# Deeper rotation of the attention key buffers (KD), from four to eight, with a separate count for the XG query buffers

A Trainium2 kernel in raw Bass, reviewed for correctness before it was run.

## The reference

~~~python
import numpy as np
import jax
import jax.numpy as jnp
def _softmax(x, axis=-1):
    return jax.nn.softmax(x, axis=axis)
def _gelu(x):
    return jax.nn.gelu(x, approximate=True)
def _silu(x):
    return jax.nn.silu(x)
def _sigmoid(x):
    return jax.nn.sigmoid(x)
def _layernorm(x, axis=-1, eps=1e-05):
    m = jnp.mean(x, axis=axis, keepdims=True)
    v = jnp.var(x, axis=axis, keepdims=True)
    return (x - m) / jnp.sqrt(v + eps)
def _scatter_add(tgt, idx, src, axis=0):
    return tgt.at[idx].add(src)
def _segment_sum(src, seg, n):
    return jax.ops.segment_sum(src, seg, n)
kernel_name = 'mk_flamingo_gated_d2_seqx_r8_c0b0f7'
def setup_inputs(seed: int=0):
    np.random.seed(seed)
    _w = jnp.asarray
    def _rec_inputs():
        import jax
        import jax.numpy as jnp
        _rk = jax.random.key(seed)
        x = 7.22e-05 + 1 * jax.random.normal(jax.random.fold_in(_rk, 1), (64, 64, 256), jnp.float32)
        _lenS = 64 - jax.random.randint(jax.random.fold_in(_rk, 7), (64,), 0, max(1, 64 // 4) + 1, jnp.int32)
        _lenS2 = 64 - jax.random.randint(jax.random.fold_in(_rk, 8), (64,), 0, max(1, 64 // 4) + 1, jnp.int32)
        _ctx_512P = jax.random.normal(jax.random.fold_in(_rk, 11), (64, 16, 64), jnp.float32)
        _ctx_512c = jax.random.dirichlet(jax.random.fold_in(_rk, 511), 0.3 * jnp.ones((16,), jnp.float32), (64, 64))
        _ctx_512t = jnp.einsum('bsk,bkd->bsd', _ctx_512c, _ctx_512P)
        _ctx_512t = _ctx_512t * jax.lax.rsqrt(jnp.mean(jnp.square(_ctx_512t)) + 1e-12) * 0.953939
        ctx_512 = -0.000514642 + 1.00011 * (_ctx_512t + 0.3 * jax.random.normal(jax.random.fold_in(_rk, 611), (64, 64, 64), jnp.float32))
        _g = jax.random.normal(jax.random.fold_in(_rk, 9001), (2, 2), jnp.float32)
        _g = jnp.sign(_g) * jnp.maximum(jnp.abs(_g), 1.0) + (_g == 0) * 1.0
        g_xattn = _g[0]
        g_ffn = _g[1]
        return (x, ctx_512, g_xattn, g_ffn)
    x, ctx_512, g_xattn, g_ffn = _rec_inputs()
    def _L0_xattn_setup():
        import jax, jax.numpy as jnp
        import numpy as np
        B, S, E = (2, 256, 256)
        QH, KVH = (32, 8)
        D = E // QH
        G = QH // KVH
        DROPOUT = 1.0
        key = jax.random.key(seed)
        k1, k2, k3 = jax.random.split(key, 3)
        q = jax.random.normal(k1, (B, S, E), dtype=jnp.float32)
        k = jax.random.normal(k2, (B, S, E // G), dtype=jnp.float32)
        v = jax.random.normal(k3, (B, S, E // G), dtype=jnp.float32)
        return {'q': q, 'k': k, 'v': v}
    _L0_xattn_all = _L0_xattn_setup()
    _L0_xattn_in = {k: v for k, v in _L0_xattn_all.items() if k in ()}
    del _L0_xattn_all
    def _L0_ffn_setup():
        import jax, jax.numpy as jnp
        import numpy as np
        H = 256
        E = 64
        I = 64
        SI = 64
        TOP_K = 8
        B, T = (2, 64)
        key = jax.random.key(seed)
        ks = jax.random.split(key, 8)
        s = 0.02
        return {'h': jax.random.normal(ks[0], (B, T, H), jnp.float32), 'gate_w': jax.random.normal(ks[1], (E, H), jnp.float32) * s, 'gu_w': jax.random.normal(ks[2], (E, 2 * I, H), jnp.float32) * s, 'dp_w': jax.random.normal(ks[3], (E, H, I), jnp.float32) * s, 'sh_gate_w': jax.random.normal(ks[4], (SI, H), jnp.float32) * s, 'sh_up_w': jax.random.normal(ks[5], (SI, H), jnp.float32) * s, 'sh_down_w': jax.random.normal(ks[6], (H, SI), jnp.float32) * s, 'sh_gate1_w': jax.random.normal(ks[7], (1, H), jnp.float32) * s}
    _L0_ffn_all = _L0_ffn_setup()
    _L0_ffn_in = {k: v for k, v in _L0_ffn_all.items() if k in ('gate_w', 'gu_w', 'dp_w', 'sh_gate_w', 'sh_up_w', 'sh_down_w', 'sh_gate1_w')}
    del _L0_ffn_all
    def _L1_xattn_setup():
        import jax, jax.numpy as jnp
        import numpy as np
        import math
        D_MODEL = 256
        N_HEADS = 16
        N_GROUPS = 4
        HEADS_PER_GROUP = N_HEADS // N_GROUPS
        HEAD_DIM = D_MODEL // N_HEADS
        B, S = (2, 256)
        key = jax.random.key(seed)
        k1, k2, k3, k4, k5 = jax.random.split(key, 5)
        q = jax.random.normal(k1, (B, S, D_MODEL), dtype=jnp.float32)
        k = jax.random.normal(k2, (B, S, N_GROUPS * HEAD_DIM), dtype=jnp.float32)
        v = jax.random.normal(k3, (B, S, N_GROUPS * HEAD_DIM), dtype=jnp.float32)
        lim = 1.0 / math.sqrt(D_MODEL)
        Wc = jax.random.uniform(k4, (D_MODEL, D_MODEL), minval=-lim, maxval=lim, dtype=jnp.float32)
        bc = jax.random.uniform(k5, (D_MODEL,), minval=-lim, maxval=lim, dtype=jnp.float32)
        return {'q': q, 'k': k, 'v': v, 'Wc': Wc, 'bc': bc}
    _L1_xattn_all = _L1_xattn_setup()
    _L1_xattn_in = {k: v for k, v in _L1_xattn_all.items() if k in ('Wc', 'bc')}
    del _L1_xattn_all
    def _L1_ffn_setup():
        import jax, jax.numpy as jnp
        import numpy as np
        FP8_MAX = 448.0
        def _fp8_matmul(x2d, w):
            scale_x = jnp.maximum(jnp.max(jnp.abs(x2d)) / FP8_MAX, 1e-06)
            scale_w = jnp.maximum(jnp.max(jnp.abs(w)) / FP8_MAX, 1e-06)
            x8 = (x2d / scale_x).astype(jnp.float8_e4m3fn)
            w8 = (w / scale_w).astype(jnp.float8_e4m3fn)
            out = jnp.matmul(x8.astype(x2d.dtype), w8.astype(x2d.dtype).T)
            return out * (scale_x * scale_w)
        key = jax.random.key(seed)
        k1, k2, k3 = jax.random.split(key, 3)
        dim = 256
        B, S = (4, 256)
        x = jax.random.normal(k1, (B, S, dim), dtype=jnp.float32)
        std = 0.5 * dim ** (-0.5)
        w_fc = jax.random.normal(k2, (4 * dim, dim), dtype=jnp.float32) * std
        w_proj = jax.random.normal(k3, (dim, 4 * dim), dtype=jnp.float32) * std
        return {'x': x, 'w_fc': w_fc, 'w_proj': w_proj}
    _L1_ffn_all = _L1_ffn_setup()
    _L1_ffn_in = {k: v for k, v in _L1_ffn_all.items() if k in ('w_fc', 'w_proj')}
    del _L1_ffn_all
    return {'x': x, 'ctx_512': ctx_512, 'g_xattn': g_xattn, 'g_ffn': g_ffn, 'L0_ffn_gate_w': _L0_ffn_in['gate_w'], 'L0_ffn_gu_w': _L0_ffn_in['gu_w'], 'L0_ffn_dp_w': _L0_ffn_in['dp_w'], 'L0_ffn_sh_gate_w': _L0_ffn_in['sh_gate_w'], 'L0_ffn_sh_up_w': _L0_ffn_in['sh_up_w'], 'L0_ffn_sh_down_w': _L0_ffn_in['sh_down_w'], 'L0_ffn_sh_gate1_w': _L0_ffn_in['sh_gate1_w'], 'L1_xattn_Wc': _L1_xattn_in['Wc'], 'L1_xattn_bc': _L1_xattn_in['bc'], 'L1_ffn_w_fc': _L1_ffn_in['w_fc'], 'L1_ffn_w_proj': _L1_ffn_in['w_proj']}
def reference(x, ctx_512, g_xattn, g_ffn, L0_ffn_gate_w, L0_ffn_gu_w, L0_ffn_dp_w, L0_ffn_sh_gate_w, L0_ffn_sh_up_w, L0_ffn_sh_down_w, L0_ffn_sh_gate1_w, L1_xattn_Wc, L1_xattn_bc, L1_ffn_w_fc, L1_ffn_w_proj):
    import jax
    import jax.numpy as jnp
    def _L0_xattn_ref(q, k, v):
        import jax, jax.numpy as jnp
        import numpy as np
        B, S, E = (2, 256, 256)
        QH, KVH = (32, 8)
        D = E // QH
        G = QH // KVH
        DROPOUT = 1.0
        b, s, _ = q.shape
        qh = q.reshape(b, s, KVH, G, D).transpose(0, 2, 3, 1, 4)
        kh = k.reshape(b, s, KVH, D).transpose(0, 2, 1, 3)
        vh = v.reshape(b, s, KVH, D).transpose(0, 2, 1, 3)
        scale = 1.0 / jnp.sqrt(jnp.float32(D))
        scores = jnp.einsum('bkgsd,bktd->bkgst', qh, kh) * scale
        attn = jax.nn.softmax(scores, axis=-1) / DROPOUT
        out = jnp.einsum('bkgst,bktd->bkgsd', attn, vh)
        return out.transpose(0, 3, 1, 2, 4).reshape(b, s, E)
    def _L0_ffn_ref(h, gate_w, gu_w, dp_w, sh_gate_w, sh_up_w, sh_down_w, sh_gate1_w):
        import jax, jax.numpy as jnp
        import numpy as np
        H = 256
        E = 64
        I = 64
        SI = 64
        TOP_K = 8
        B, T = (2, 64)
        Bb, Tt, Hh = h.shape
        x = h.reshape(Bb * Tt, Hh)
        N = x.shape[0]
        logits = x @ gate_w.T
        topv, topi = jax.lax.top_k(logits, TOP_K)
        rw = jax.nn.softmax(topv.astype(jnp.float32), axis=-1).astype(x.dtype)
        W = jnp.zeros((N, E), x.dtype).at[jnp.arange(N)[:, None], topi].set(rw)
        gu = jnp.einsum('nh,eih->nei', x, gu_w)
        gate, up = (gu[..., :I], gu[..., I:])
        inter = jax.nn.silu(gate) * up
        inter_w = inter * W[:, :, None]
        out = jnp.einsum('nei,ehi->nh', inter_w, dp_w)
        sh_inter = jax.nn.silu(x @ sh_gate_w.T) * (x @ sh_up_w.T)
        sh_out = sh_inter @ sh_down_w.T
        sh_g = jax.nn.sigmoid(x @ sh_gate1_w.T)
        out = out + sh_g * sh_out
        return out.reshape(Bb, Tt, Hh)
    def _L1_xattn_ref(q, k, v, Wc, bc):
        import jax, jax.numpy as jnp
        import numpy as np
        import math
        D_MODEL = 256
        N_HEADS = 16
        N_GROUPS = 4
        HEADS_PER_GROUP = N_HEADS // N_GROUPS
        HEAD_DIM = D_MODEL // N_HEADS
        B, S = (2, 256)
        b, s, _ = q.shape
        qh = q.reshape(b, s, N_GROUPS, HEADS_PER_GROUP, HEAD_DIM).transpose(0, 2, 3, 1, 4)
        kh = k.reshape(b, s, N_GROUPS, HEAD_DIM).transpose(0, 2, 1, 3)
        vh = v.reshape(b, s, N_GROUPS, HEAD_DIM).transpose(0, 2, 1, 3)
        scale = 1.0 / math.sqrt(HEAD_DIM)
        scores = jnp.einsum('bghsd,bgtd->bghst', qh, kh) * scale
        probs = jax.nn.softmax(scores, axis=-1)
        out = jnp.einsum('bghst,bgtd->bghsd', probs, vh)
        out = out.transpose(0, 3, 1, 2, 4).reshape(b, s, D_MODEL)
        return out @ Wc.T + bc
    def _L1_ffn_ref(x, w_fc, w_proj):
        import jax, jax.numpy as jnp
        import numpy as np
        FP8_MAX = 448.0
        def _fp8_matmul(x2d, w):
            scale_x = jnp.maximum(jnp.max(jnp.abs(x2d)) / FP8_MAX, 1e-06)
            scale_w = jnp.maximum(jnp.max(jnp.abs(w)) / FP8_MAX, 1e-06)
            x8 = (x2d / scale_x).astype(jnp.float8_e4m3fn)
            w8 = (w / scale_w).astype(jnp.float8_e4m3fn)
            out = jnp.matmul(x8.astype(x2d.dtype), w8.astype(x2d.dtype).T)
            return out * (scale_x * scale_w)
        shape = x.shape
        x2d = x.reshape(-1, shape[-1])
        h = _fp8_matmul(x2d, w_fc)
        h = jnp.square(jax.nn.relu(h))
        out = _fp8_matmul(h, w_proj)
        return out.reshape(*shape[:-1], -1)
    x = x + jnp.tanh(g_xattn[0]) * _L0_xattn_ref(_layernorm(x, axis=-1), ctx_512, ctx_512)
    x = x + jnp.tanh(g_ffn[0]) * _L0_ffn_ref(_layernorm(x, axis=-1), L0_ffn_gate_w, L0_ffn_gu_w, L0_ffn_dp_w, L0_ffn_sh_gate_w, L0_ffn_sh_up_w, L0_ffn_sh_down_w, L0_ffn_sh_gate1_w)
    x = x + jnp.tanh(g_xattn[1]) * _L1_xattn_ref(_layernorm(x, axis=-1), ctx_512, ctx_512, L1_xattn_Wc, L1_xattn_bc)
    x = x + jnp.tanh(g_ffn[1]) * _L1_ffn_ref(_layernorm(x, axis=-1), L1_ffn_w_fc, L1_ffn_w_proj)
    return x
_drawn_inputs = setup_inputs
def setup_inputs(seed=0):
    import zlib
    import numpy as np
    out = dict(_drawn_inputs(seed))
    spreads = {'g_ffn': (-1.0, 0.6)}
    factors = {'L0_ffn_gate_w': 8.0,
     'L0_ffn_gu_w': 8.0,
     'L0_ffn_dp_w': 8.0,
     'L0_ffn_sh_gate_w': 7.557,
     'L0_ffn_sh_up_w': 8.0,
     'L0_ffn_sh_down_w': 8.0,
     'L0_ffn_sh_gate1_w': 8.0,
     'L1_xattn_bc': 6.024}
    for name, (base, spread) in spreads.items():
        noise = np.random.default_rng([zlib.crc32(name.encode()), seed]).standard_normal(out[name].shape)
        drawn = base * np.exp(spread * noise) if base else spread * noise
        out[name] = jnp.asarray(drawn.astype(out[name].dtype))
    for name, factor in factors.items():
        out[name] = (out[name] * factor).astype(out[name].dtype)
    return out
~~~

## The kernel before

This version passed the check below.

Parts that the change does not touch are left out, as marked.

~~~python
import numpy as np
import concourse.bass as bass
from concourse import mybir
ALU = mybir.AluOpType
ACT = mybir.ActivationFunctionType
AX = mybir.AxisListType
F32 = mybir.dt.float32
F16 = mybir.dt.float16
BF16 = mybir.dt.bfloat16
I32 = mybir.dt.int32
RMAX = bass.bass_isa.ReduceOp.max
P = 128
B, S, H = 64, 64, 256
C = 64
NT = B * S // P
G = 4
E, I = 64, 64
NPAIR = E // 2
CH = 512
NCH = B * S // CH
TPC = CH // P
KT = H // P
FF = 1024
NF = FF // P
PW = KT * 2 * P + H
SMW = 4 * 64
EW = 3 * H
SW = KT * P + H
EX1 = E + 1
XW = 2 * H + 2 * E
NHALF = 2
HT = NT // NHALF
HTOK = HT * P
TILES = 192
GT = 4
NG = TILES // GT
TQ = 3
NROW = 16
LNB = 8
NYA = 8
RS = HTOK + P
XROWS = E * RS + P
YROWS = TILES * P
EPS = 1e-5
FP8_MAX = 448.0
GRID = float(2 ** 20)
FLOOR = 1.5 * 2.0 ** 14
SHORT_GRID = 17.0
SHORT_FLOOR = 1.5 * 2.0 ** -2
ROOT_MAX = FP8_MAX ** 0.5
FGRP = 4
LAST = (NT + 1, NT + 3)
LAYERS = ((8, 8), (4, 16))
NKD = 4
def const_columns():
    at, out = 0, {}
    for name, width in (("ident", P), ("ones0", 8), ("ones1", 4), ("part0", 2), ("part1", 1)):
        out[name] = (at, width)
        at += width
    return out, at
def attention_table():
    cols, width = const_columns()
    t = np.zeros((P, width), np.float32)
    r = np.arange(P)[:, None]
    def put(name, block):
        a, w = cols[name]
        t[:, a:a + w] = block.reshape(P, w)
    put("ident", np.eye(P))
    for layer, (nk, d) in enumerate(LAYERS):
        put(f"ones{layer}", np.arange(nk)[None, :] % 2 == (r >= S))
        rp = 2 * P // nk
        put(f"part{layer}", (r % 64 // rp == np.arange(64 // rp)[None, :]) * (r % rp < 2 * d))
    return t
def route_columns():
    at, out = 0, {}
    for name, width in (("tri", P), ("ones", P), ("ident", P), ("sel", EX1), ("base", E), ("upto", E), ("below", E), ("part", E)):
        out[name] = (at, width)
        at += width
    return out, at
def route_table():
# ... lines 81 to 87 left out
    put("ones", np.ones((P, P)))
    put("ident", np.eye(P))
    put("sel", (r % E == np.arange(EX1)[None, :] % E) * 1.0)
    put("base", np.broadcast_to(np.arange(E)[None, :] * (RS // P) + 1, (P, E)))
# ... lines 92 to 112 left out
def own_table():
    r, out = np.arange(P)[:, None], []
    for nk, d in LAYERS:
        out.append(np.repeat(-1.0 * (r % (2 * P // nk) - 2 * d == np.arange(2)[None, :]), S, axis=1))
    return np.concatenate(out, axis=1).astype(np.float32)
def const_table():
    return np.concatenate([attention_table(), route_table(), tile_table(), own_table()], axis=1)
def known(t):
    return isinstance(t, int)
def stand_alone(eng, side):
    eng.sem_inc(side, 1)
def inside(t):
    return not known(t) or 0 <= t < NT
def past(t, n):
    return not known(t) or t >= n
def sweep(eng, step, last):
    for t in range(-3, 4):
        step(t, t % NKD)
    with eng.Fori(4, NT - 7, NKD) as t:
        for q in range(NKD):
            step(t + q, q)
    for t in range(NT - 4, last + 1):
        step(t, t % NKD)
def chunks(eng, body):
    body(0, False, True)
    with eng.Fori(1, NCH - 1) as c:
        body(c, True, True)
    body(NCH - 1, True, False)
def tiles(eng, n, body, tail=0):
    body(0, 0)
    body(1, 1)
    with eng.Fori(2, n - tail - 1, 2) as t:
        body(t, 0)
        body(t + 1, 1)
    for t in range(n - tail, n):
        body(t, t % 2)
def flamingo_block(nc, x_in, ctx, ctxT, gates, consts, wpairs, wsmall, wshdown, wc_in, bc_in, wfc_in, wproj_in, out):
    sb = lambda name, shape, dt=F32: nc.alloc_sbuf_tensor(name, shape, dt)
# ... lines 151 to 155 left out
    RW = region[:, :].rearrange("p (e w) -> p e w", w=EW)
    V = sb("V", [P, B, C])
    KD = [sb(f"KD{n}", [P, 2, 2 * S]) for n in range(NKD)]
# ... lines 159 to 163 left out
    AM, HM, FS = sb("AM", [P, NT]), sb("HM", [P, NCH * NF // FGRP]), sb("FS", [P, 24])
# ... lines 165 to 171 left out
    def carve(shape, dt=F32):
        n = int(np.prod(shape))
        size = 4 if dt in (F32, I32) else 2
        a = used[0]
        used[0] += -(-n * size // 64) * 16
        assert used[0] <= arena_bytes // 4, used[0] * 4
        v = arena[:, a:a + -(-n * size // 4)]
        if dt != F32:
            v = v.bitcast(dt)
        if len(shape) == 2:
            v = v.rearrange("p (a b) -> p a b", b=shape[1])
        if len(shape) == 3:
            v = v.rearrange("p (a b c) -> p a b c", b=shape[1], c=shape[2])
        if len(shape) == 4:
            v = v.rearrange("p (a b c d) -> p a b c d", b=shape[1], c=shape[2], d=shape[3])
        return v
    XG = [carve([G, P]) for _ in range(NKD)]
    Q1 = [carve([G, P], F16) for _ in range(2)]
    Q2 = [carve([G, P]) for _ in range(2)]
    K16 = [carve([2, 4 * S], F16) for _ in range(2)]
    VD = [carve([2, P]) for _ in range(2)]
    EX = [carve([512]) for _ in range(8)]
    PVS = carve([G, P])
    RC = carve([G, 8])
    ON = [carve([H]) for _ in range(2)]
    ont_at = used[0]
    stage = [(carve([2 * KT, 2, I]), carve([2, H])) for _ in range(2)]
    used[0] = ont_at
    ONT = [carve([KT, P]) for _ in range(2)]
    XD = [carve([H]) for _ in range(2)]
    used[0] = 0
    rcols, RCW = route_columns()
    RCST = carve([RCW], F16)
    TAB = carve([NHALF, 2, TILES], I32)
# ... lines 206 to 209 left out
    XN = [carve([H]) for _ in range(2)]
    kept = V[:, :, :].rearrange("p b c -> p (b c)")
    kept16 = kept.bitcast(F16)
    ROW = [carve([XW], F16) for _ in range(4)] + [kept16[:, XW * n:XW * (n + 1)] for n in range(NROW - 4)]
    at_row = kept.bitcast(I32)[:, (NROW - 4) * XW // 2:(NROW - 4) * XW // 2 + NT * 8].rearrange("p (t k) -> p t k", k=8)
    mvr, ver, rsr = carve([NT, 2]), carve([NT, 1]), carve([NT, 1])
    XT = [carve([2 * KT, P], F16) for _ in range(2)]
    LG = [carve([E + 1]) for _ in range(2)]
    v8, p8 = [carve([8]) for _ in range(2)], [carve([8]) for _ in range(2)]
    nv, su, ri, th, sg = ([carve([1]) for _ in range(2)] for _ in range(5))
    MR, EXL, WU, WD = ([carve([E]) for _ in range(2)] for _ in range(4))
    P1, P8 = carve([NT, E]), carve([NT, 8])
    OFF = carve([NHALF, E])
    MK, SUM = ([carve([E], F16) for _ in range(2)] for _ in range(2))
    STH, SGU, SIN = carve([P]), carve([P]), carve([P])
    SIH, SIL = carve([P], F16), carve([P], F16)
# ... lines 226 to 231 left out
    AB, OH = carve([NHALF, TILES], F16), carve([NHALF, TILES], F16)
    RO = carve([NHALF, TILES])
    ZERO = idx[:, :, :].rearrange("p t k -> p (t k)").bitcast(F16)
    used[0] = after_table
    RAW = [[carve([XW], F16) for _ in range(TQ)] for _ in range(2)]
    XTP = [[carve([XW // P, P], F16) for _ in range(TQ)] for _ in range(2)]
    XTD = [carve([XW // P, P], F16) for _ in range(4)]
    INNER = [carve([GT * P]) for _ in range(2)]
    IN, SL = [v[0:I] for v in INNER], [v[I:P] for v in INNER]
    IH, IL = ([carve([GT, P], F16) for _ in range(2)] for _ in range(2))
    WS = [carve([GT]) for _ in range(2)]
    YS = [carve([GT, H]) for _ in range(2)]
    xs = [nc.dram_tensor(f"xs{h}", (XROWS, XW), F16, kind="Internal").ap() for h in range(NHALF)]
    ys = [nc.dram_tensor(f"ys{h}", (YROWS, H), F32, kind="Internal").ap() for h in range(NHALF)]
    used[0] = 0
    R, HS = ([carve([CH]) for _ in range(4)] for _ in range(2))
    CC, UU = ([carve([CH], BF16) for _ in range(4)] for _ in range(2))
    used[0] = 4 * 4 * CH
    YO = [carve([2 * H]) for _ in range(2)]
    CX = [arena[:, n * 2 * CH:(n + 1) * 2 * CH] for n in range(2)]
    UX = [arena[:, n * 2 * CH:(n + 1) * 2 * CH] for n in range(2, 4)]
    fr = region[:, :].bitcast(F32)
    XF = fr[:, 0:KT * NT * P].rearrange("p (k n) -> p k n", k=KT)
    WF = fr[:, 8192:8192 + KT * FF]
    WP = fr[:, 10240:10240 + NF * H]
# ... lines 257 to 264 left out
    bank8 = nc.alloc_psum_tensor("bank", [P, 8 * 512], F32)
    bank = [bank8[:, n * 512:(n + 1) * 512] for n in range(8)]
    def cv(name):
        a, w = cols[name]
        return cst[:, a:a + w]
    ident = cv("ident")
    tpb = [bank[n].bitcast(F16)[:, 0:2 * KT * P].rearrange("p (n t) -> p n t", n=2 * KT) for n in range(2)]
    tpm = [bank[n].bitcast(F16)[:, 0:XW].rearrange("p (n t) -> p n t", t=P) for n in range(2)]
# ... lines 273 to 289 left out
    FIRST = ((0, 8), (8, B))
# ... lines 291 to 297 left out
    LNA = {n: sem("ln_" + n) for n in lnames}
    LND = {n: sem("lnd_" + n) for n in lnames}
    names = ("t1_ready", "q_ready", "bias_in", "vd_set", "vd_ready", "k16_ready", "mx_ready", "mx_done", "t2_ready", "q2_ready",
             "sc_ready", "ex_ready", "pv_ready", "pvs_ready", "ot_ready", "rc_done", "on_ready",
             "ont_ready", "onts_ready", "y_ready", "x_done")
    later = ("bias_in", "ont_ready", "onts_ready", "y_ready")
    A = [{n: sem(f"{n}{layer}") for n in names if layer or n not in later} for layer in range(2)]
    STAT_BASE = [0, NT, 2 * NT, 0]
    LNS = [LNA, LNA, LNA, LND]
# ... lines 307 to 310 left out
    def tile_x(t):
        return x[:, bass.ds(t, 1), :].rearrange("p a h -> p (a h)") if not known(t) else x[:, t, :]
    def attention_shape(layer):
        nk, d = LAYERS[layer]
        return nk, d, nk // 2, C + nk, G * nk * S // 512, nk // 4
    def value_blocks(layer, j, half):
        nk, d = LAYERS[layer]
        return VD[j][half * S:(half + 1) * S].rearrange("p b (n h w) -> p b n h w", h=2, w=P // nk)[:, :, :, half, 0:d]
    def value_rows(layer, t, half):
        d = LAYERS[layer][1]
        return V[half * S:(half + 1) * S, bass.ds(t * 2, 2), :].rearrange("p b (n r) -> p b n r", r=2 * d)[:, :, :, half * d:(half + 1) * d]
    rnames = ("hi", "lo", "tp", "xt", "lg", "top", "ex", "inner", "place", "whi", "rk", "small", "split", "base", "gu", "sth", "sih", "sih2", "sdn",
              "xadd", "cn", "table", "est")
    R_ = {n: sem("r_" + n) for n in rnames}
    TABLE_DONE = 5 * NHALF + 12 + NT
    TOP = ("copy", "top", "negated", "replaced", "mask", "sum")
    INNER_STEPS = ("gate", "product", "low", "gain")
    PLACE = ("weighted", "position", "total", "first8", "inverse", "weight", "index", "low")
# ... lines 329 to 334 left out
    mnames = ("xd", "gu", "sl", "ws", "in", "ih", "ih2", "il", "dn", "ye", "ya")
    M = {n: sem("m_" + n) for n in mnames}
    NGG = NHALF * NG
    fnames = ("tp_ready", "xf_ready", "am_done", "amx", "ams", "abs_ready", "c_done", "sx_ready", "u_done", "x8_ready",
              "wam", "was", "wabs", "wc_done", "wu_done", "w8_ready", "hm_done",
              "hr", "fs", "h_ready", "r_ready", "hs_ready", "hc_done", "hu_done", "h8_ready", "y_ready", "y_done")
    F = {n: sem("f_" + n) for n in fnames}
    with nc.Block() as block:
        def kd_done(t, q, layer):
            before = 0 if layer == 0 else 16 * LAYERS[0][0] * NT // NKD
            return before + 16 * LAYERS[layer][0] * (t + NKD - q) // NKD if known(t) else before + 4 * LAYERS[layer][0] * t + 4 * LAYERS[layer][0] * (NKD - q)
        FILLS = 16 * NHALF * 2 * (NPAIR - 1)
        @block.sync
        def _(sp):
            sp.dma_start(cst[:, :], consts[:, 0:CW]).then_inc(d_small, 16)
            sp.dma_start(x[:, 0:4, :], xv[:, 0:4, :]).then_inc(d_x[0], 16)
            for n, g in enumerate(gates):
                sp.dma_start(gate[:, 2 * n:2 * n + 2], g.rearrange("(a d) -> a d", a=1).to_broadcast([P, 2])).then_inc(d_small, 16)
            def own_rows(layer):
                nk, d = LAYERS[layer]
                a = CW + RCW + TCW + layer * 2 * S
                rp = 2 * P // nk
                for q in range(NKD):
                    for n in range(nk // 2):
                        at = slice(n * rp + 2 * d, n * rp + 2 * d + 2)
                        sp.dma_start(KD[q][at], consts[at, a:a + 2 * S].unsqueeze(1).to_broadcast([2, 2, 2 * S])).then_inc(d_own, 16)
            def keys(t, layer):
                nk, d = LAYERS[layer]
                if t >= NKD:
                    sp.wait_ge(A[layer]["sc_ready"], (t - NKD + 1) * nk // 2)
                for k in range(nk):
                    at = k // 2 * (2 * P // nk) + k % 2 * d
                    sp.dma_start(KD[t % NKD][at:at + d, :, k % 2 * S:(k % 2 + 1) * S],
                                 ctxT[k * d:(k + 1) * d, 2 * t * S:2 * (t + 1) * S].rearrange("c (b s) -> c b s", b=2)).then_inc(d_kd[t % NKD], 16)
# ... lines 369 to 374 left out
            for t in range(2):
                keys(t, 0)
            values(0)
            def pair(n, dst, done):
                sp.dma_start(dst[0].rearrange("p m e i -> p (m e i)"), wpairs[:, bass.ds(n, 1), 0:KT * 2 * P].rearrange("p a w -> p (a w)")).then_inc(done, 16)
                for e in range(2):
                    for half in range(2):
                        sp.dma_start(dst[1][half * I:(half + 1) * I, e, :], wpairs[e * I:(e + 1) * I, bass.ds(n, 1), KT * 2 * P:PW].rearrange("p a w -> p (a w)")).then_inc(done, 16)
            for n in range(2):
                pair(n, stage[n], d_stage[n])
            for t in range(2, NKD):
                keys(t, 0)
            sp.dma_start(x[:, 4:12, :], xv[:, 4:12, :]).then_inc(d_x[1], 16)
            values(1)
            sp.dma_start(x[:, 12:NT, :], xv[:, 12:NT, :]).then_inc(d_x[2], 16)
            sp.wait_ge(half_set, 3)
            def pads(n):
                e0, e1 = E * n // (NPAIR - 2), E * (n + 1) // (NPAIR - 2)
                for h in range(NHALF):
                    pad = xs[h][0:E * RS, :].rearrange("(e r) w -> r e w", r=RS)[0:P]
                    for a, z in ((0, 2 * H), (2 * H, XW)):
                        sp.dma_start(pad[:, e0:e1, a:z], ZERO[:, 0:z - a].unsqueeze(1).to_broadcast([P, e1 - e0, z - a])).then_inc(d_fill, 16)
                        if n == 0:
                            sp.dma_start(xs[h][E * RS:E * RS + P, a:z], ZERO[:, 0:z - a]).then_inc(d_fill, 16)
            for n in range(2, NPAIR):
                if n + 2 < NT:
                    keys(n + 2, 0)
                sp.wait_ge(wlo_done, 2 * (n - 1))
                if n > 2:
                    sp.wait_ge(d_w, 80 * (n - 2))
                pair(n, stage[n % 2], d_w)
                pads(n - 2)
            sp.wait_ge(A[0]["x_done"], NT)
            sp.wait_ge(wlo_done, 2 * NPAIR)
            sp.dma_start(rcf, consts[:, CW:CW + RCW]).then_inc(d_route, 16)
            sp.dma_start(tiles_c, consts[:, CW + RCW:CW + RCW + TCW]).then_inc(d_route, 16)
# ... lines 411 to 441 left out
            for g in range(NGG + 1):
# ... lines 443 to 449 left out
                if g == NG:
                    sp.wait_ge(kd_zero, 2 * NKD)
                    own_rows(1)
                    for t in range(NKD):
                        keys(t, 1)
                if NG <= g < NGG and (g - NG) % 6 == 0:
                    again((g - NG) // 6)
# ... lines 457 to 465 left out
            for t in range(NKD, NT):
                keys(t, 1)
            with sp.Fori(0, NCH) as c:
                for i in range(2):
                    sp.wait_ge(F["y_done"], 2 * c + i + 1)
# ... lines 471 to 475 left out
        def _(pool):
# ... lines 477 to 486 left out
            def attention(layer, a):
                nk, d, npair, w, nmx, _ = attention_shape(layer)
                hk = nk // 2
                ones = cv(f"ones{layer}")
                pool.wait_ge(d_own, 16 * NKD * (npair if layer == 0 else 6))
                if layer == 0:
                    pool.wait_ge(d_small, 16 * 3)
                else:
                    pool.wait_ge(M["ye"], NGG)
                    pool.wait_ge(M["ya"], NGG)
                for j in range(2):
                    pool.memset(VD[j].rearrange("p b w -> p (b w)"), 0.0).then_inc(a["vd_set"], 1)
                for q in range(NKD):
                    pool.memset(XG[q].rearrange("p g w -> p (g w)"), 0.0).then_inc(a["vd_set"], 1)
                pool.wait_ge(a["vd_set"], 2)
                for j in range(2):
                    for b in range(2):
                        pool.tensor_copy(VD[j][:, b, :].rearrange("p (k w) -> p k w", k=nk)[:, :, d], ones).then_inc(a["vd_set"], 1)
                def step(t, q):
                    j = q % 2
                    if inside(t + 2):
                        if past(t, 0):
                            pool.wait_ge(a["mx_ready"], (t + 1) * nmx)
                        pool.wait_ge(d_kd[(q + 2) % NKD], kd_done(t + 2, (q + 2) % NKD, layer))
                        stand_alone(pool, side_v)
                        n = nk // 4
                        pool.tensor_tensor(K16[j][:, :, 0:hk * S].rearrange("p b (n t) -> p b n t", n=n), KD[(q + 2) % NKD][:, :, :].unsqueeze(2).to_broadcast([P, 2, n, 2 * S]),
                                           cv(f"part{layer}").unsqueeze(1).unsqueeze(3).to_broadcast([P, 2, n, 2 * S]), ALU.mult).then_inc(a["k16_ready"], 1)
# ... lines 515 to 520 left out
                    if inside(t + 3):
                        rstd(t + 3, 1 - j, 0 if layer == 0 else 2)
                    if layer == 1 and inside(t):
                        pool.wait_ge(LNA["out"], STAT_BASE[2] + t + 1)
                        pool.tensor_tensor(tile_x(t), tile_x(t), bcg, ALU.add).then_inc(a["bias_in"], 1)
                    if layer == 0 and inside(t + 1):
                        if known(t) and t in (-1, 2):
                            pool.wait_ge(d_ctx[t > 0], 32)
                        if past(t, 1):
                            pool.wait_ge(a["pv_ready"], t)
                            stand_alone(pool, side_v)
                        pool.tensor_tensor(VD[1 - j].rearrange("p b (n h w) -> p (b n) h w", h=2, w=P // nk)[:, :, :, 0:d],
                                           V[:, bass.ds((t + 1) * 2, 2), :].rearrange("p b (n h d) -> p (b n) h d", h=2, d=d),
                                           ones[:, 0:2].unsqueeze(1).unsqueeze(3).to_broadcast([P, 2 * npair, 2, d]), ALU.mult).then_inc(a["vd_ready"], 1)
                    if layer == 0 and inside(t - 1):
                        pool.wait_ge(wlo_done, 2 * t - 1)
                        stand_alone(pool, side_v)
                        pool.wait_ge(a["vd_ready"], min(t + 2, NT) if known(t) else t + 2)
                        stand_alone(pool, side_v)
                        pool.tensor_tensor(RW[I:P, bass.ds(2 * t - 2, 2), KT * P:SW], stage[1 - j][1][I:P],
# ... lines 541 to 543 left out
                if layer == 0:
                    sweep(pool, step, LAST[layer])
                else:
                    for t in range(-3, LAST[layer] + 1):
                        for n in range(9 * (t + 3) // 2, min(9 * (t + 4) // 2, 8 * HT)):
# ... lines 549 to 586 left out
            def rounded_x(c, j):
                if known(c) and c == 0:
                    return
                pool.wait_ge(F["sx_ready"], c)
# ... lines 591 to 599 left out
        def _(act):
            def weight_magnitudes(n):
                act.wait_ge(F["was"], 3)
                if n >= 2:
                    act.wait_ge(F["w8_ready"], n - 1)
                src = (WF, WP)[n // 2][:, (n % 2) * 2 * CH:(n % 2 + 1) * 2 * CH]
                act.activation(CW8[n % 2], src, ACT.Abs, scale=FS[:, 18 + n // 2:19 + n // 2]).then_inc(F["wabs"], 1)
            act.wait_ge(d_small, 16 * 3)
            act.activation(tg[:, :], gate[:, :], ACT.Tanh).then_inc(tanh_done, 1)
            def attention(layer, a):
                nk, d, npair, w, nmx, nsc = attention_shape(layer)
                act.wait_ge(a["vd_set"], 6 + NKD)
                if layer == 1:
                    act.wait_ge(d_ctx[0], 32 + 8 * 32)
                def exps(t, j, n):
                    if past(t, 2):
                        act.wait_ge(a["pv_ready"], t - 1)
                    act.wait_ge(a["sc_ready"], t * npair + n + 1)
                    act.activation(EX[4 * j + n], bank[4 + n], ACT.Exp, scale=d ** -0.5).then_inc(a["ex_ready"], 1)
                def step(t, q):
                    j = q % 2
# ... lines 621 to 639 left out
                    if layer == 0 and inside(t):
                        if known(t) and t < 2:
                            act.wait_ge(d_stage[t], 80)
                        else:
                            act.wait_ge(d_w, 80 * (t - 1))
                        act.copy(gu_view(t, 0), stage[j][0].rearrange("p m e i -> p e m i")).then_inc(whi_done, 1)
# ... lines 646 to 649 left out
                    if layer == 1 and inside(t - 4):
                        act.wait_ge(F["tp_ready"], t - 3)
                        act.copy(XF[:, :, bass.ds((t - 4) * P, P)], bank[7][:, 0:H].rearrange("p (k t) -> p k t", k=KT)).then_inc(F["xf_ready"], 1)
                    if layer == 1 and known(t) and 0 <= t < 4:
                        weight_magnitudes(t)
                sweep(act, step, LAST[layer])
# ... lines 656 to 765 left out
        def _(dve):
# ... lines 767 to 778 left out
            def weight_scales(s):
# ... lines 780 to 782 left out
                elif s == 1:
                    biggest(FS[:, 2:3], WP, F["wam"])
                else:
                    dve.wait_ge(F["amx"], 1)
                    dve.tensor_scalar(FS[:, 9:11], FS[:, 4:6], 1.0 / FP8_MAX, 1e-6, ALU.mult, ALU.max).then_inc(F["was"], 1)
# ... lines 788 to 803 left out
            def attention(layer, a):
                nk, d, npair, w, nmx, nsc = attention_shape(layer)
                gpu, hk = G // nmx, nk // 2
                ln = 0 if layer == 0 else 2
                if layer == 0:
                    for q in range(NKD):
                        dve.memset(KD[q][:, :, :].rearrange("p b t -> p (b t)"), 0.0).then_inc(kd_zero, 1)
                    dve.wait_ge(tanh_done, 1)
                    dve.wait_ge(half_set, 3)
                else:
                    dve.wait_ge(d_late, 16 * 2)
                    dve.tensor_scalar(bcg, bc, tg[:, 1:2], None, ALU.mult).then_inc(bcg_done, 1)
                    dve.wait_ge(bcg_done, 1)
                def heads(ap):
                    return ap.rearrange("p (k g d) -> p g k d", g=G, d=d)
                def maxima(t, q, u):
                    gp, r = u // 2, u % 2
                    dve.wait_ge(a["mx_ready"], t * nmx + u + 1)
                    n, rp = npair // 2, P // npair
                    dve.tensor_reduce(XG[q][:, gp * 2 * gpu:(gp + 1) * 2 * gpu, :].rearrange("p g (m w) -> p g m w", w=rp)[:, :, r * n:(r + 1) * n, 2 * d:2 * d + 2],
                                      bank[2 + r].rearrange("p (g n k t) -> p g n k t", n=n, k=2, t=S),
                                      AX.X, ALU.max).then_inc(a["mx_done"], 1)
                o = bank[1].rearrange("p (g k w) -> p g k w", g=G, k=nk)
                def inverse(t):
                    dve.wait_ge(a["ot_ready"], t + 1)
                    dve.reciprocal(RC[:, :, 0:nk], o[:, :, :, d]).then_inc(a["rc_done"], 1)
                def weighted(t, j):
                    dve.wait_ge(a["rc_done"], t + 1)
                    dve.tensor_tensor(heads(ON[j]), o[:, :, :, 0:d],
                                      RC[:, :, 0:nk].unsqueeze(3).to_broadcast([P, G, nk, d]), ALU.mult).then_inc(a["on_ready"], 1)
                def query(t, j, q):
                    norm(t, j, ln, XG[q].rearrange("p g (n w) -> p g n w", n=npair)[:, :, :, 0:2 * d].rearrange("p g n (k d) -> p g n k d", d=d),
                         tile_x(t).rearrange("p (n k g d) -> p g n k d", n=npair, g=G, d=d))
                def first_step(t, q):
                    j = q % 2
                    if inside(t + 1):
                        maxima(t + 1, (q + 1) % NKD, 0)
                        maxima(t + 1, (q + 1) % NKD, 1)
                    if inside(t - 2):
                        inverse(t - 2)
                    if inside(t + 3):
                        if known(t) and t == -3:
                            dve.wait_ge(d_x[0], 16)
                        if known(t) and t in (1, 3):
                            dve.wait_ge(d_x[(t + 1) // 2], 16)
                        dve.bn_stats(st[:, 1 - j, :], tile_x(t + 3)).then_inc(LNA["stats"], 1)
                    if inside(t - 2):
                        weighted(t - 2, j)
                    if inside(t + 3):
                        dve.wait_ge(LNA["stats"], t + 4)
                        stand_alone(dve, side_v)
                        dve.bn_aggr(mv[:, 1 - j, :], st[:, 1 - j, :]).then_inc(LNA["mv"], 1)
                    if inside(t + 1):
                        maxima(t + 1, (q + 1) % NKD, 2)
                        maxima(t + 1, (q + 1) % NKD, 3)
                    if inside(t - 2):
                        dve.wait_ge(a["on_ready"], t - 1)
                        dve.scalar_tensor_tensor(tile_x(t - 2), ON[j], tg[:, 0:1], tile_x(t - 2), ALU.mult, ALU.add).then_inc(a["x_done"], 1)
                    if inside(t + 3):
                        query(t + 3, 1 - j, (q + 3) % NKD)
                def second_step(t, q):
                    j = q % 2
                    if inside(t + 1):
                        maxima(t + 1, (q + 1) % NKD, 0)
                        maxima(t + 1, (q + 1) % NKD, 1)
                    if inside(t - 2):
                        inverse(t - 2)
                        weighted(t - 2, j)
                    if inside(t - 3):
                        dve.wait_ge(a["x_done"], t - 2)
                        stats(t - 3, 3 - j, 3)
                    if inside(t + 3):
                        dve.wait_ge(d_ya[(t + 3) % NYA], 16 * 8 * ((t + 3) // NYA + 1))
                        stats(t + 3, 1 - j, ln)
                    if inside(t - 3):
                        if past(t, 5):
                            dve.wait_ge(F["tp_ready"], t - 4)
                        norm(t - 3, 3 - j, 3, XD[1 - j], tile_x(t - 3))
                    if inside(t + 3):
                        query(t + 3, 1 - j, (q + 3) % NKD)
                    if inside(t - 3):
                        dve.wait_ge(LND["out"], t - 2)
                        dve.tensor_reduce(AM[:, bass.ds(t - 3, 1)], XD[1 - j], AX.X, ALU.max, apply_absolute_value=True).then_inc(F["am_done"], 1)
                    if inside(t - 2):
                        dve.wait_ge(a["y_ready"], t - 1)
                        dve.wait_ge(a["bias_in"], t - 1)
                        dve.scalar_tensor_tensor(tile_x(t - 2), bank[6][:, H:2 * H], tg[:, 1:2], tile_x(t - 2), ALU.mult, ALU.add).then_inc(a["x_done"], 1)
                if layer == 0:
                    sweep(dve, first_step, LAST[layer])
                else:
                    for t in range(-3, LAST[layer] + 1):
                        second_step(t, t % NKD)
# ... lines 896 to 944 left out
            def top(t):
# ... lines 946 to 961 left out
                if t >= 1:
                    dve.wait_ge(R_["rk"], t)
                else:
                    dve.wait_ge(R_["base"], 1)
                before = rcv("base") if t % HT == 0 else SUM[j]
                dve.tensor_tensor(SUM[1 - j], before, MK[j], ALU.add).then_inc(R_["top"], 1)
            def places(t):
                j = t % 2
# ... lines 970 to 1103 left out
            def first_pass(c, j):
                if not known(c) or c + 1 < NCH:
                    round_x(c + 1, 1 - j)
                for half in range(2):
# ... lines 1108 to 1150 left out
        def _(pe):
            def attention(layer, a):
                nk, d, npair, w, nmx, nsc = attention_shape(layer)
                gpu, hk = G // nmx, nk // 2
                if layer == 0:
                    pe.wait_ge(d_small, 16 * 3)
                ln = STAT_BASE[0 if layer == 0 else 2]
                def maxima(t, j, gp):
                    if past(t, 1) or gp >= 1:
                        pe.wait_ge(a["mx_done"], t * nmx + 2 * gp)
# ... lines 1161 to 1193 left out
                def step(t, q):
                    j = q % 2
                    if inside(t - 2):
                        pe.wait_ge(a["pvs_ready"], t - 1)
                        for g in range(G):
                            mm = pe.transpose(bank[1][:, g * P:(g + 1) * P], PVS[:, g, :], ident)
                        mm.then_inc(a["ot_ready"], 1)
                    if inside(t):
                        pe.wait_ge(a["q2_ready"], t + 1)
                        scores(t, q)
                    if inside(t + 1):
                        for gp in range(1, nmx // 2):
                            maxima(t + 1, 1 - j, gp)
                    if inside(t + 2):
                        pe.wait_ge(LNA["out"], ln + t + 3)
                        if past(t, -1):
                            pe.wait_ge(a["q2_ready"], min(t + 1, NT) if known(t) else t + 1)
                        for g in range(G):
                            mm = pe.transpose(bank[0][:, g * P:(g + 1) * P], XG[(q + 2) % NKD][:, g, :], ident)
                        mm.then_inc(a["t1_ready"], 1)
                    if inside(t - 1):
                        values(t - 1, 1 - j)
                    if inside(t + 1):
                        pe.wait_ge(a["mx_done"], (t + 2) * nmx)
                        pe.wait_ge(a["q_ready"], min(t + 3, NT) if known(t) else t + 3)
                        for g in range(G):
                            mm = pe.transpose(bank[0][:, g * P:(g + 1) * P], XG[(q + 1) % NKD][:, g, :], ident)
                        mm.then_inc(a["t2_ready"], 1)
                    if inside(t - 2) and layer == 1:
                        pe.wait_ge(a["on_ready"], t - 1)
                        if past(t, 3):
                            pe.wait_ge(a["x_done"], t - 2)
                        for k in range(KT):
                            mm = pe.transpose(bank[6][:, k * P:(k + 1) * P], ON[j][:, k * P:(k + 1) * P], ident)
                        mm.then_inc(a["ont_ready"], 1)
                    if inside(t + 2):
                        pe.wait_ge(a["q_ready"], t + 3)
                        pe.wait_ge(a["k16_ready"], t + 3)
                        maxima(t + 2, j, 0)
                    if inside(t - 2) and layer == 1:
                        pe.wait_ge(a["onts_ready"], t - 1)
# ... lines 1235 to 1237 left out
                    if layer == 1 and inside(t - 4):
                        pe.wait_ge(LND["out"], t - 3)
                        if past(t, 5):
                            pe.wait_ge(F["xf_ready"], t - 4)
                        for k in range(KT):
                            mm = pe.transpose(bank[7][:, k * P:(k + 1) * P], XD[j][:, k * P:(k + 1) * P], ident)
                        mm.then_inc(F["tp_ready"], 1)
                if layer == 1:
                    pe.wait_ge(d_late, 16 * 2)
                pe.wait_ge(d_own, 16 * NKD * (npair if layer == 0 else 6))
                pe.wait_ge(A[layer]["vd_set"], 6 + NKD)
                sweep(pe, step, LAST[layer])
            attention(0, A[0])
            pe.wait_ge(A[0]["x_done"], NT)
            pe.wait_ge(d_route, 16 * 5)
            def turn(t):
                pe.wait_ge(R_["lo"], t + 1)
                if t >= 2:
                    pe.wait_ge(R_["xt"], t - 1)
                for n in range(2 * KT):
                    mm = pe.transpose(tpb[t % 2][:, n, :], ROW[t % NROW][:, n * P:(n + 1) * P], rcv("ident"))
                mm.then_inc(R_["tp"], 1)
            def ranks(t):
# ... lines 1261 to 1264 left out
                pe.matmul(bank[4 + j][:, 0:E], rcv("tri"), MK[j], start=True, stop=False)
                mm = pe.matmul(bank[4 + j][:, 0:E], rcv("ones"), rcv("base") if t % HT == 0 else SUM[j], start=False, stop=True)
                if t % HT == HT - 1:
                    mm = pe.matmul(bank[4 + j][0:E, E:E + 1], SUM[1 - j], rcv("ones")[:, 0:1], start=True, stop=True)
# ... lines 1269 to 1331 left out
            def turn_rows(g, q):
# ... lines 1333 to 1335 left out
                if n >= 2:
                    before = n - 2
                    if before % TQ == 1:
                        pe.wait_ge(M["xd"], before // TQ + 1)
                    else:
                        pe.wait_ge(R_["xt"], NT + before // TQ * 2 + before % TQ // 2 + 1)
                for m in range(XW // P):
                    mm = pe.transpose(tpm[n % 2][:, m, :], RAW[g % 2][q][:, m * P:(m + 1) * P], rcv("ident"))
                mm.then_inc(R_["tp"], 1)
            def gate_up(g, q, v):
# ... lines 1346 to 1349 left out
                if q == 0:
                    pe.wait_ge(M["xd"], g + 1)
                    pe.wait_ge(R_["xt"], NT + 2 * g + 2)
                    pe.wait_ge(d_xr[g % 4], 16 * GT * (g // 4 + 1))
                xt = XTP[j][q] if q < TQ else XTD[g % 4]
                wx = RW[:, bass.ds(v[q], 1), :].rearrange("p a w -> p (a w)")
                split(gub[j][:, q * P:(q + 1) * P], lambda a, w, k: wx[:, w * SW + k * P:w * SW + (k + 1) * P],
# ... lines 1357 to 1433 left out
def kernel(**inputs):
# ... lines 1435 to 1461 left out
    for name, v in arrays.items():
        v = np.ascontiguousarray(v)
        data[f"in_{name}"] = v
        args[name] = nc.dram_tensor(f"in_{name}", v.shape, mybir.dt.from_np(v.dtype), kind="ExternalInput").ap()
    out = nc.dram_tensor("out", (B * S, H), F32, kind="ExternalOutput").ap()
# ... lines 1467 to 1471 left out
~~~

## The change

The change gives the attention phases eight key buffers instead of four, so that key loads on the sync queue run further ahead of the scores that consume them. The query buffers `XG` stay at four under a new constant `NXG`. The sweep's dynamic loop becomes eight steps per trip, `kd_done` is rewritten for the new depth, and the prologue and the weight-pair loop issue keys up to `NKD - 4` tiles ahead of the pair index.

~~~diff
--- before.py
+++ after.py
@@ -50,9 +50,10 @@
 ROOT_MAX = FP8_MAX ** 0.5
 FGRP = 4
 LAST = (NT + 1, NT + 3)
 LAYERS = ((8, 8), (4, 16))
-NKD = 4
+NKD = 8
+NXG = 4
 def const_columns():
     at, out = 0, {}
     for name, width in (("ident", P), ("ones0", 8), ("ones1", 4), ("part0", 2), ("part1", 1)):
         out[name] = (at, width)
@@ -127,9 +128,9 @@
     return not known(t) or t >= n
 def sweep(eng, step, last):
     for t in range(-3, 4):
         step(t, t % NKD)
-    with eng.Fori(4, NT - 7, NKD) as t:
+    with eng.Fori(4, NT - 2 * NKD + 5, NKD) as t:
         for q in range(NKD):
             step(t + q, q)
     for t in range(NT - 4, last + 1):
         step(t, t % NKD)
@@ -184,9 +185,9 @@
             v = v.rearrange("p (a b c) -> p a b c", b=shape[1], c=shape[2])
         if len(shape) == 4:
             v = v.rearrange("p (a b c d) -> p a b c d", b=shape[1], c=shape[2], d=shape[3])
         return v
-    XG = [carve([G, P]) for _ in range(NKD)]
+    XG = [carve([G, P]) for _ in range(NXG)]
     Q1 = [carve([G, P], F16) for _ in range(2)]
     Q2 = [carve([G, P]) for _ in range(2)]
     K16 = [carve([2, 4 * S], F16) for _ in range(2)]
     VD = [carve([2, P]) for _ in range(2)]
@@ -340,10 +341,12 @@
               "hr", "fs", "h_ready", "r_ready", "hs_ready", "hc_done", "hu_done", "h8_ready", "y_ready", "y_done")
     F = {n: sem("f_" + n) for n in fnames}
     with nc.Block() as block:
         def kd_done(t, q, layer):
+            nk = LAYERS[layer][0]
+            each = 16 * nk // NKD
             before = 0 if layer == 0 else 16 * LAYERS[0][0] * NT // NKD
-            return before + 16 * LAYERS[layer][0] * (t + NKD - q) // NKD if known(t) else before + 4 * LAYERS[layer][0] * t + 4 * LAYERS[layer][0] * (NKD - q)
+            return before + each * (t + NKD - q) if known(t) else t * each + (before + each * (NKD - q))
         FILLS = 16 * NHALF * 2 * (NPAIR - 1)
         @block.sync
         def _(sp):
             sp.dma_start(cst[:, :], consts[:, 0:CW]).then_inc(d_small, 16)
@@ -381,9 +384,9 @@
                     for half in range(2):
                         sp.dma_start(dst[1][half * I:(half + 1) * I, e, :], wpairs[e * I:(e + 1) * I, bass.ds(n, 1), KT * 2 * P:PW].rearrange("p a w -> p (a w)")).then_inc(done, 16)
             for n in range(2):
                 pair(n, stage[n], d_stage[n])
-            for t in range(2, NKD):
+            for t in range(2, NKD - 2):
                 keys(t, 0)
             sp.dma_start(x[:, 4:12, :], xv[:, 4:12, :]).then_inc(d_x[1], 16)
             values(1)
             sp.dma_start(x[:, 12:NT, :], xv[:, 12:NT, :]).then_inc(d_x[2], 16)
@@ -396,10 +399,10 @@
                         sp.dma_start(pad[:, e0:e1, a:z], ZERO[:, 0:z - a].unsqueeze(1).to_broadcast([P, e1 - e0, z - a])).then_inc(d_fill, 16)
                         if n == 0:
                             sp.dma_start(xs[h][E * RS:E * RS + P, a:z], ZERO[:, 0:z - a]).then_inc(d_fill, 16)
             for n in range(2, NPAIR):
-                if n + 2 < NT:
-                    keys(n + 2, 0)
+                if n + NKD - 4 < NT:
+                    keys(n + NKD - 4, 0)
                 sp.wait_ge(wlo_done, 2 * (n - 1))
                 if n > 2:
                     sp.wait_ge(d_w, 80 * (n - 2))
                 pair(n, stage[n % 2], d_w)
@@ -495,9 +498,9 @@
                     pool.wait_ge(M["ye"], NGG)
                     pool.wait_ge(M["ya"], NGG)
                 for j in range(2):
                     pool.memset(VD[j].rearrange("p b w -> p (b w)"), 0.0).then_inc(a["vd_set"], 1)
-                for q in range(NKD):
+                for q in range(NXG):
                     pool.memset(XG[q].rearrange("p g w -> p (g w)"), 0.0).then_inc(a["vd_set"], 1)
                 pool.wait_ge(a["vd_set"], 2)
                 for j in range(2):
                     for b in range(2):
@@ -607,9 +610,9 @@
             act.wait_ge(d_small, 16 * 3)
             act.activation(tg[:, :], gate[:, :], ACT.Tanh).then_inc(tanh_done, 1)
             def attention(layer, a):
                 nk, d, npair, w, nmx, nsc = attention_shape(layer)
-                act.wait_ge(a["vd_set"], 6 + NKD)
+                act.wait_ge(a["vd_set"], 6 + NXG)
                 if layer == 1:
                     act.wait_ge(d_ctx[0], 32 + 8 * 32)
                 def exps(t, j, n):
                     if past(t, 2):
@@ -836,10 +839,10 @@
                          tile_x(t).rearrange("p (n k g d) -> p g n k d", n=npair, g=G, d=d))
                 def first_step(t, q):
                     j = q % 2
                     if inside(t + 1):
-                        maxima(t + 1, (q + 1) % NKD, 0)
-                        maxima(t + 1, (q + 1) % NKD, 1)
+                        maxima(t + 1, (q + 1) % NXG, 0)
+                        maxima(t + 1, (q + 1) % NXG, 1)
                     if inside(t - 2):
                         inverse(t - 2)
                     if inside(t + 3):
                         if known(t) and t == -3:
@@ -853,20 +856,20 @@
                         dve.wait_ge(LNA["stats"], t + 4)
                         stand_alone(dve, side_v)
                         dve.bn_aggr(mv[:, 1 - j, :], st[:, 1 - j, :]).then_inc(LNA["mv"], 1)
                     if inside(t + 1):
-                        maxima(t + 1, (q + 1) % NKD, 2)
-                        maxima(t + 1, (q + 1) % NKD, 3)
+                        maxima(t + 1, (q + 1) % NXG, 2)
+                        maxima(t + 1, (q + 1) % NXG, 3)
                     if inside(t - 2):
                         dve.wait_ge(a["on_ready"], t - 1)
                         dve.scalar_tensor_tensor(tile_x(t - 2), ON[j], tg[:, 0:1], tile_x(t - 2), ALU.mult, ALU.add).then_inc(a["x_done"], 1)
                     if inside(t + 3):
-                        query(t + 3, 1 - j, (q + 3) % NKD)
+                        query(t + 3, 1 - j, (q + 3) % NXG)
                 def second_step(t, q):
                     j = q % 2
                     if inside(t + 1):
-                        maxima(t + 1, (q + 1) % NKD, 0)
-                        maxima(t + 1, (q + 1) % NKD, 1)
+                        maxima(t + 1, (q + 1) % NXG, 0)
+                        maxima(t + 1, (q + 1) % NXG, 1)
                     if inside(t - 2):
                         inverse(t - 2)
                         weighted(t - 2, j)
                     if inside(t - 3):
@@ -879,9 +882,9 @@
                         if past(t, 5):
                             dve.wait_ge(F["tp_ready"], t - 4)
                         norm(t - 3, 3 - j, 3, XD[1 - j], tile_x(t - 3))
                     if inside(t + 3):
-                        query(t + 3, 1 - j, (q + 3) % NKD)
+                        query(t + 3, 1 - j, (q + 3) % NXG)
                     if inside(t - 3):
                         dve.wait_ge(LND["out"], t - 2)
                         dve.tensor_reduce(AM[:, bass.ds(t - 3, 1)], XD[1 - j], AX.X, ALU.max, apply_absolute_value=True).then_inc(F["am_done"], 1)
                     if inside(t - 2):
@@ -1208,17 +1211,17 @@
                         pe.wait_ge(LNA["out"], ln + t + 3)
                         if past(t, -1):
                             pe.wait_ge(a["q2_ready"], min(t + 1, NT) if known(t) else t + 1)
                         for g in range(G):
-                            mm = pe.transpose(bank[0][:, g * P:(g + 1) * P], XG[(q + 2) % NKD][:, g, :], ident)
+                            mm = pe.transpose(bank[0][:, g * P:(g + 1) * P], XG[(q + 2) % NXG][:, g, :], ident)
                         mm.then_inc(a["t1_ready"], 1)
                     if inside(t - 1):
                         values(t - 1, 1 - j)
                     if inside(t + 1):
                         pe.wait_ge(a["mx_done"], (t + 2) * nmx)
                         pe.wait_ge(a["q_ready"], min(t + 3, NT) if known(t) else t + 3)
                         for g in range(G):
-                            mm = pe.transpose(bank[0][:, g * P:(g + 1) * P], XG[(q + 1) % NKD][:, g, :], ident)
+                            mm = pe.transpose(bank[0][:, g * P:(g + 1) * P], XG[(q + 1) % NXG][:, g, :], ident)
                         mm.then_inc(a["t2_ready"], 1)
                     if inside(t - 2) and layer == 1:
                         pe.wait_ge(a["on_ready"], t - 1)
                         if past(t, 3):
@@ -1244,9 +1247,9 @@
                         mm.then_inc(F["tp_ready"], 1)
                 if layer == 1:
                     pe.wait_ge(d_late, 16 * 2)
                 pe.wait_ge(d_own, 16 * NKD * (npair if layer == 0 else 6))
-                pe.wait_ge(A[layer]["vd_set"], 6 + NKD)
+                pe.wait_ge(A[layer]["vd_set"], 6 + NXG)
                 sweep(pe, step, LAST[layer])
             attention(0, A[0])
             pe.wait_ge(A[0]["x_done"], NT)
             pe.wait_ge(d_route, 16 * 5)
~~~

## The check

The check is the build for the chip, then a run in the instruction-level simulator with its race detector on. The run must end, and the outputs must be finite and agree with the reference within bounds. The ways it can end:

A. it passes
B. a data race: two accesses to the same memory (SBUF, PSUM or DRAM) that nothing orders, a PSUM bank conflict among them
C. a semaphore race: a wait that different increments can meet, or an increment or clear that is not ordered with a wait and can change what the wait sees
D. deadlock or hang: instructions wait on each other for ever, whether the build finds the cycle, the simulator stops, or the run times out
E. NaN or inf turns up in an output or on the way
F. wrong values: finite, but they differ from the reference by more than the check allows
G. a read of memory that was never written or still holds another tile's data, or an access out of bounds
H. the build refuses the kernel: no space, an operand or instruction that the hardware rules do not allow, or a check of the builder such as low-precision accumulation
I. the chip stops the program with an error

## The review, before the run

**Loop coverage.** NT = 32. The prologue covers t = -3..3. `Fori(4, NT - 2 * NKD + 5, NKD)` is Fori(4, 21, 8), with trips 4, 12, 20, so it covers tiles 4..27. The epilogue starts at 28. No tile is missed or repeated.

**Slot index in the loop (least trusted).** The loop body still calls `step(t + q, q)`. With NKD = 4 the loop base was a multiple of 4, so q equalled tile % NKD. Now the base is 4, 12 or 20, each 4 mod 8, so q is (tile - 4) % 8. Prologue and epilogue pass `t % NKD`, and the writer uses `KD[t % NKD]` and `d_kd[t % NKD]`. Every loop step therefore names a KD slot four away from the one that holds its tile.

- **XG:** `(q + 1) % NXG` and its siblings are unaffected, because a shift of 4 vanishes modulo 4.
- **j:** `q % 2` is also unaffected.
- **KD:** every use of it in the loop is wrong.

**KD[0] at tile 4.**
- PE runs `scores(t, q)` as scores(4, 0). The body of `scores` is not shown. Its q argument and the `sc_ready` guard in `keys` say that it reads `KD[q]`, here KD[0]. Tile 4's keys are in KD[4].
- At n = 4 the sync engine issues `keys(n + NKD - 4, 0)`, which is keys(8), into KD[0]. Its only guard is `sc_ready >= (8 - 8 + 1) * 4 = 4`, meaning tile 0's scores are done.
- Nothing makes PE wait for `d_kd[0] >= 256`, and nothing makes keys(8) wait for scores(4).
- The DMA write and the PE read of KD[0] are therefore unordered in either direction.
- Both are reached. SP needs `wlo_done >= 4` and `d_w >= 80` from n = 3 to get there. PE needs only `q2_ready >= 5`, which rests on K16 and norm work from Pool steps up to 3.

**d_kd counts at tile 4.**
- Pool step 4 (q = 0) waits on `d_kd[2]` for kd_done(6, 2): 6·16 + 16·(8-2) = 192. Tile 2 brings that semaphore to 128 and tile 10 brings it to 256, so 192 falls in the middle of tile 10's eight DMAs.
- keys(10) is issued at n = 6, after SP passes `wlo_done >= 8` at n = 5.
- The eighth increment appears to come from Pool's own step 4, in the block `if layer == 0 and inside(t - 1)`. That block follows the blocked wait. After step 3 the count is at most 7.
- Pool and SP therefore wait on each other, and the run would stop there. PE can still advance to scores(4, 0) first, so the KD[0] race comes earlier in execution.
- If that wait were met, Pool would build K16 for tile 6 from KD[2], which is the wrong tile. The values would then be wrong too.

**Checked and found consistent.**
- `kd_done` with an honest q: each = 2·nk, so each·(t + 8 - q) is 16·nk per use of a slot. `before` for layer 1 is 512, which is four layer-0 uses of 128.
- Key issue order in layer 0: 0, 1, then 2..5, then 6..31 from n = 2..27. All 32 are issued once.
- `vd_set`: 2 + 4 + NXG = 10, and the waits are `6 + NXG`.
- `d_own`: eight slots times 4 row DMAs for layer 0, and a further 8·2 for layer 1. This matches 16·NKD·4 and 16·NKD·6.
- XG reuse: still four deep with the same waits, and the slots match across DVE and PE.
- Layer-1 DVE uses `second_step(t, t % NKD)` statically. Its use of q modulo 4 or 2 is right.
- Space: four more KD tiles cost 4 KiB per partition. The Trainium skill's "SBUF" page puts about 208 KiB in reach on trn2. `region` (about 96 KiB), x (32 KiB), V (16 KiB) and the arena seem to leave room, but the arena size is not shown.
- Semaphores: four more `d_kd` should fit.
- Numerics: the arithmetic is unchanged.

**Ranking.** The race on KD[0] is reachable before the Pool/SP cycle stops progress. A detector that reports only after the run would show the hang instead. The wait for 192 inside a group of concurrent DMAs would be a semaphore fault if it were ever met.

Chances: A 1%, B 60%, C 6%, D 25%, E 1%, F 3%, G 1%, H 3%, I 0%.

Forecast: B

## The result

The version failed with a data race.

~~~text
RaceCondition: Single-core race (core 0)
READ(KD0) without proper synchronization with prior op WRITE(KD0) that updates d_kd0 to 144, but this READ only waited on d_kd0 >= 128. The prior op is SDMA packets on HWDGE queue of SP (qSPDynamicHW) engines 0,1,2,3,4,5,6,7 (#138 on engine 0).
Prior Instruction I-196 :  SP DMACopy wait:S[sc_ready0]>=4 out=[dt.float32@KD0_set:[[256, 8], [128, 2], [1, 64]]] in=[dt.float32@in_ctxT_set+1024:[[4096, 8], [64, 2], [1, 64]]] queue=qSPDynamicHW mode=Copy oob_is_err=True cce_op=AluOpType.bypass single_packet=False ant_dge_precooked=True  update:S[d_kd0]+=16
Current Instruction I-17115 :  PE Matmult wait:S[ex_ready0]>=R[PE_tmp_17112] out=[dt.float32@bank_set+2048:[[4096, 128], [1, 256]]] in=[dt.float32@arena_set+2560:[[12800, 32], [128, 4], [1, 64]], dt.float32@KD0_set:[[256, 32], [1, 128]]] start_tensor_calc=True stop_tensor_calc=True tile_size=(32, 128) tile_position=(0, 0) 
~~~

## The repair

A later version passed the same check. Against the failing version:

~~~diff
--- before.py
+++ after.py
@@ -125,19 +125,19 @@
 def inside(t):
     return not known(t) or 0 <= t < NT
 def past(t, n):
     return not known(t) or t >= n
 def sweep(eng, step, last):
     for t in range(-3, 4):
         step(t, t % NKD)
     with eng.Fori(4, NT - 2 * NKD + 5, NKD) as t:
         for q in range(NKD):
-            step(t + q, q)
+            step(t + q, (4 + q) % NKD)
     for t in range(NT - 4, last + 1):
         step(t, t % NKD)
 def chunks(eng, body):
     body(0, False, True)
     with eng.Fori(1, NCH - 1) as c:
         body(c, True, True)
     body(NCH - 1, True, False)
 def tiles(eng, n, body, tail=0):
     body(0, 0)
~~~

## Why

**The fault.** Four lines of the failing version disagree about which key buffer a tile lives in.

- `with eng.Fori(4, NT - 2 * NKD + 5, NKD) as t:` gives loop bases 4, 12 and 20.
- `step(t + q, q)` passes q = 0..7 as the slot.
- The writer uses `KD[t % NKD]` and signals `d_kd[t % NKD]`.
- `NKD = 8` makes each base 4 modulo 8.

With `NKD = 4` the base was a multiple of NKD, so q was the tile modulo NKD. With eight it is four off on every loop step. The unrolled parts pass `t % NKD` and are right. The `step` line stands unchanged in the diff.

**The message.**

- I-196 reads `in_ctxT_set+1024`. Tile t starts at column 2·t·64 = 128·t, so this is tile 8, and offset 0 in the rows makes it k = 0.
- Its wait `S[sc_ready0]>=4` is (8 - 8 + 1)·8 // 2, the release of slot 0 by tile 0.
- Tile 0's eight DMAs bring `d_kd0` to 128, and this one takes it to 144.
- I-17115 writes `bank_set+2048`, which is bank 4, from KD0. Its wait on `ex_ready0` takes its value from a register, so it lies in the dynamic loop. The KD0 operand fits q = 0.

The bound of 128 places the read on the first trip, tile 4. Pool step -2 waited for kd_done(0, 0) = 16·8 = 128, and PE inherits that through `k16_ready`. Before a second trip, Pool's q = 6 step would wait on `d_kd[0]` for 16·12 + 16·8 = 320, and PE would inherit that instead.

So scores(4, 0) reads KD0 while keys(8) may fill it. The wait in keys(8) asks only for tile 0's scores, and of the loads into KD0 PE knows only tile 0's. Nothing orders the two. Neither load holds tile 4's keys, which are in KD[4].

**The repair.** It is one line, `step(t + q, (4 + q) % NKD)`.

- Bases 4, 12 and 20 make the slot equal to the tile modulo 8.
- scores(4, 4) now reads KD[4]. Its next writer, keys(12), waits for `sc_ready` >= 20, which includes tile 4's scores.
- Pool's first loop step asks `d_kd[6]` for 96 + 32 = 128, exactly tile 6's load.
- `q % 2` and `% NXG` are unchanged by a shift of four.

This is a cure: it adds no wait and puts readers and writer on the same slot. The repair has no other lines. The new `kd_done`, the `NXG` split and the key prefetch stand unchanged in the later version that passed.

**Not settled.** By count, Pool's first loop step waits for `d_kd[2]` >= 192. Only keys(10) can supply that, and SP issues it after `wlo_done` >= 8. The eighth increment appears to come later in that same Pool step. That cycle would stop the run (not run). The body of `scores` is left out; the message confirms that it reads KD0 there.

## On a chip

It would do harm: the matmul for tile 4 would use tile 0's or tile 8's keys, or a mixture, and by count the Pool and SP waits would then hang. The wrong slot and the waits rest on the code; that the completion semaphore is the ordering a kernel author has for a DMA's data is in the Trainium skill's "DMA: Bandwidth & Descriptors". No chip run is shown.

## The review in hindsight

The review was right, in letter and cause. The deciding step was checking the unchanged call `step(t + q, q)` against the new loop base: "Now the base is 4, 12 or 20, each 4 mod 8, so q is (tile - 4) % 8." It then followed the wrong slot to a concrete pair, keys(8) into KD[0] under `sc_ready` >= 4 against scores(4, 0), and the tool named that pair.

It inferred that `scores` reads `KD[q]` from its argument and the guard in `keys`, and said so; the message bears this out.

It also found the wait for 192 on `d_kd[2]` and the Pool/SP cycle, and had to choose which fault shows first. It settled that by noting that PE can reach scores(4, 0) without Pool's blocked step. The run reports the race; it does not show the hang either way.

## What to carry to other kernels

When the depth of a buffer ring changes, recompute the slot index in every unrolled loop body against the loop's start value. A body index q equals the tile modulo the depth only if the start is a multiple of the depth, and the call that relies on this may not appear in the diff as changed. Compare, for the first loop trip, the slot the writer uses with the slot each reader names, and the semaphore value each wait asks for with a whole number of loads.
